# A change to a kernel

A Trainium2 kernel in Tile for eight cores. Each change is traced through the code before it is run; then its result is given, and at the end why.

## The inputs

From the reference program:

~~~python
kernel_name = 'mk_flamingo_gated_d1_seqx_r2_0164e8'
~~~

The reference program's inputs, by name, type and shape, before any split over the cores:

~~~text
x: bfloat16 [4, 2048, 512]
ctx_768: bfloat16 [4, 77, 384]
g_xattn: bfloat16 [1]
g_ffn: bfloat16 [1]
L0_xattn_Wq: bfloat16 [512, 1024]
L0_xattn_Wk: bfloat16 [384, 1024]
L0_xattn_Wv: bfloat16 [384, 1024]
L0_xattn_Wo: bfloat16 [1024, 512]
L0_xattn_bo: bfloat16 [512]
L0_ffn_W: bfloat16 [8, 512, 512]
L0_ffn_b: bfloat16 [8, 512]
L0_ffn_logits: bfloat16 [8]
L0_ffn_u: bfloat16 [8]
~~~

## The kernel

This version passes the check below.

~~~python
import math
from concourse import bass, mybir
from concourse.libnrt import ArmIdentity
from concourse.masks import make_identity
from concourse.kernels.custom_comms.operand import get_peer_info
ACT = mybir.ActivationFunctionType
ALU = mybir.AluOpType
AX = mybir.AxisListType
ENG = mybir.EngineType
BF = mybir.dt.bfloat16
F32 = mybir.dt.float32
U32 = mybir.dt.uint32
H, DH, J = 16, 64, 77
D, CD, ID = 512, 384, 1024
NT = 8
PW = 2 * J
UW = 8 * J
VS = 128 + PW
EPS = 1e-5
SCALE = 0.125
N_ARMS = 128
XG = (2, 2, 4)
HB = 2 * PW
def input_shard_spec():
    return {
        "x": (("core_a", "core_b"), "hbm", None),
        "ctx_768": (("core_a", "core_b"), None, None),
        "L0_xattn_Wq": (None, "hbm"),
        "L0_xattn_Wk": (None, "hbm"),
        "L0_xattn_Wv": (None, "hbm"),
        "L0_xattn_Wo": ("hbm", None),
    }
def _root_table():
    arms = [ArmIdentity(k, n=N_ARMS) for k in range(N_ARMS)]
    return {(a.node_id_4, a.logical): a.pa for a in arms}
def kernel(tc, ins, outs):
    nc = tc.nc
    ins = {k: (v[:] if len(v.shape) == 1 else v[tuple([slice(None)] * len(v.shape))]) for k, v in ins.items()}
    x, ctx = ins["x"], ins["ctx_768"]
    out = outs[0][:, :, :].flatten_outer_dims()
    xin = x.flatten_outer_dims().rearrange("(t p) d -> p t d", p=128)
    roots = _root_table()
    with (
        tc.sbuf_pool(name="const", bufs=1) as cp,
        tc.sbuf_pool(name="stat", bufs=6) as sp,
        tc.sbuf_pool(name="work", bufs=3) as wp,
        tc.psum_pool(name="psS", bufs=2) as psS,
        tc.psum_pool(name="psT", bufs=2) as psT,
        tc.psum_pool(name="psM", bufs=2) as psM,
        tc.collective(replica_groups=[list(range(8))],
                      shared_outs=[(recv := cp.tile([128, 7, NT, D], BF, name="recv"))[:],
                                   (aoth := cp.tile([128, 4, UW + 2], BF, name="aoth"))[:],
                                   (both := cp.tile([128, 5, D], BF, name="both"))[:]], sems=NT + 6) as cc,
        tc.manual_schedule(engines={ENG.PE, ENG.Activation, ENG.DVE, ENG.Pool}),
    ):
        ys = cp.tile([128, NT, D], BF, name="ys")
        x_t = [cp.tile([128, n, D], BF, name=f"xg{i}") for i, n in enumerate(XG)]
        x_sb = [x_t[i][:, j, :] for i, n in enumerate(XG) for j in range(n)]
        ctx_sb = cp.tile([J, CD], BF, name="ctx")
        wk = cp.tile([128, 3, 512], BF, name="wk")
        wq = [cp.tile([128, 4, 256], BF, name=f"wq{i}") for i in range(2)]
        wv = cp.tile([128, 3, 512], BF, name="wv")
        wo = cp.tile([128, 4, D], BF, name="wo")
        wf = cp.tile([128, 4, D], BF, name="wf")
        wfc = cp.tile([128, 4, D], BF, name="wfc")
        bf_bc = cp.tile([128, D], BF, name="bf_bc")
        bo_sb = cp.tile([1, D], BF, name="bo_sb")
        g_sb = cp.tile([128, 2], BF, name="g_sb")
        lu = cp.tile([1, 2, 8], BF, name="lu")
        def xload(i):
            t0 = sum(XG[:i])
            (nc.scalar if i == 2 else nc.sync).dma_start(x_t[i][:], xin[:, t0:t0 + XG[i], :])
        nc.scalar.dma_start(wk[:], ins["L0_xattn_Wk"].rearrange("(c p) n -> p c n", p=128))
        nc.scalar.preload_act_table_set("natural_log_exp_and_others")
        nc.scalar.dma_start(g_sb[:, 0:1], ins["g_xattn"].partition_broadcast(128))
        nc.scalar.dma_start(g_sb[:, 1:2], ins["g_ffn"].partition_broadcast(128))
        nc.scalar.dma_start(lu[:, 0, :], ins["L0_ffn_logits"].unsqueeze(0))
        nc.scalar.dma_start(lu[:, 1, :], ins["L0_ffn_u"].unsqueeze(0))
        nc.sync.dma_start(ctx_sb[:], ctx[0])
        for i in range(2):
            nc.sync.dma_start(wq[i][:], ins["L0_xattn_Wq"].rearrange("(c p) n -> p c n", p=128)
                              [:, :, i * 256:(i + 1) * 256])
        xload(0)
        nc.sync.dma_start(wv[:], ins["L0_xattn_Wv"].rearrange("(c p) n -> p c n", p=128))
        nc.sync.dma_start(bo_sb[:], ins["L0_xattn_bo"].unsqueeze(0))
        nc.sync.dma_start(wo[:], ins["L0_xattn_Wo"].rearrange("(c p) n -> p c n", p=128))
        xload(1)
        ident = cp.tile([128, 128], BF, name="ident")
        make_identity(nc, ident[:])
        kbd = cp.tile([128, 4, PW], BF, name="kbd")
        vz = cp.tile([128, 4 * VS], BF, name="vz")
        bown = cp.tile([128, 5, D], BF, name="bown")
        aown = cp.tile([128, 4, UW + 2], BF, name="aown")
        nc.gpsimd.memset(aown[:, :, UW:UW + 2], 1.0)
        ab, bb = [aown, aoth], [bown, both]
        wqT = cp.tile([128, 4, D], BF, name="wqT")
        xTs = [cp.tile([128, 4, 128], BF, name=f"xT{t}") for t in range(NT)]
        ctxT = cp.tile([128, 3, J], BF, name="ctxT")
        warm = cp.tile([128, 512], BF, name="warm")
        nc.vector.memset(warm[:].bitcast(U32), 0)
        epsb = cp.tile([128, 1], F32, name="epsb")
        nc.vector.memset(epsb[:], EPS)
        lnsc = cp.tile([128, 1], F32, name="lnsc")
        nc.vector.memset(lnsc[:], math.log(SCALE))
        nmean = cp.tile([128, 128], BF, name="nmean")
        nc.vector.memset(nmean[:], -1.0 / D)
        nc.vector.memset(kbd[:].bitcast(U32), 0)
        nc.vector.memset(vz[:].bitcast(U32), 0)
        NP = 4
        pbuf = []
        for i in range(NP):
            pb = cp.tile([128, 5 * 128], BF, name=f"pb{i}")
            nc.vector.memset(pb[:, UW:], 0.0)
            if i % 2 == 0:
                nc.vector.memset(pb[:, UW:UW + 1], 1.0)
            pbuf.append(pb)
        bsel = cp.tile([1, 128], BF, name="bsel")
        nc.vector.memset(bsel[:], 0.0)
        th = cp.tile([128, 2], F32, name="th")
        def gates(step):
            if step == 0:
                nc.scalar.activation(th[:], g_sb[:], ACT.Exp, scale=2.0)
                nc.gpsimd.tensor_scalar(th[:], th[:], 1.0, None, ALU.add)
            else:
                nc.vector.reciprocal(th[:], th[:])
                nc.gpsimd.tensor_scalar(th[:], th[:], -2.0, 1.0, ALU.mult, ALU.add)
                r = UW - 4 * 128
                nc.gpsimd.tensor_copy(bsel[:, r:r + 1], th[0:1, 0:1])
        sel = cp.tile([1, 64], F32, name="sel")
        lmax, lsum, gum, z, mx = sel[:, 0:1], sel[:, 1:2], sel[:, 8:16], sel[:, 16:24], sel[:, 24:32]
        ex = sel[:, 32:40]
        idx = cp.tile([1, 8], U32, name="idx")
        def expert(step):
            if step == 0:
                nc.vector.tensor_reduce(lmax, lu[:, 0, :], AX.X, ALU.max)
                nc.gpsimd.tensor_tensor(z, lu[:, 0, :], lmax.to_broadcast([1, 8]), ALU.subtract)
            elif step == 1:
                nc.scalar.activation(gum, lu[:, 1, :], ACT.Ln)
                nc.scalar.activation(ex, z, ACT.Exp)
                nc.scalar.activation(gum, gum, ACT.Ln, scale=-1.0)
            elif step == 2:
                nc.vector.tensor_reduce(lsum, ex, AX.X, ALU.add)
            elif step == 3:
                nc.scalar.activation(lsum, lsum, ACT.Ln)
                nc.gpsimd.tensor_tensor(z, z, lsum.to_broadcast([1, 8]), ALU.subtract)
                nc.gpsimd.tensor_tensor(z, z, gum, ALU.subtract)
            else:
                nc.vector.max(mx, z)
                nc.vector.max_index(idx[:], mx, z)
                e = nc.sync.value_load(idx[0:1, 0:1], min_val=0, max_val=7)
                nc.sync.dma_start(
                    wf[:], ins["L0_ffn_W"][bass.ds(e, 1), :, :].rearrange("o (c p) n -> p (o c) n", p=128))
                nc.sync.dma_start(
                    bf_bc[:], ins["L0_ffn_b"][bass.ds(e, 1), :].rearrange("o d -> (o d)").partition_broadcast(128))
        def warm_up(n):
            ps = psM.tile([128, 512], F32, tag="M", name="warm_ps")
            for _ in range(n):
                nc.tensor.matmul(ps[:], warm[:, 0:128], warm[:], start=True, stop=True)
        def stats(src, ag):
            st = sp.tile([128, 6], F32, tag="bst", name="bst")
            nc.vector.bn_stats(st[:], src)
            nc.vector.bn_aggr(ag, st[:])
        sx = cp.tile([128, NT], F32, name="sx")
        sxx = cp.tile([128, NT], F32, name="sxx")
        rs1 = cp.tile([128, NT], F32, name="rs1")
        junk = cp.tile([128, D], BF, name="junk")
        def ln1_sq(t):
            nc.scalar.activation(junk[:], x_sb[t], ACT.Square, accum_out=sxx[:, t:t + 1])
        def ln1_mean(t):
            s1 = sx[:, t:t + 1]
            nc.scalar.activation(s1, s_ps[t, 0][:, 1, HB:HB + 1], ACT.Square, scale=1.0 / D)
            nc.gpsimd.tensor_scalar(s1, s1, -1.0, EPS, ALU.mult, ALU.add)
        def ln1_rstd(t):
            rs = rs1[:, t:t + 1]
            nc.scalar.activation(rs, sxx[:, t:t + 1], ACT.Ln, bias=sx[:, t:t + 1], scale=1.0 / D)
            nc.scalar.activation(rs, rs, ACT.Exp, bias=lnsc[:], scale=-0.5)
        xT_ps = {}
        def xT(t):
            xT_ps[t] = psT.tile([128, 5, 128], BF, tag="T", name="xT_ps")
            for k in range(4):
                nc.tensor.transpose(xT_ps[t][:, k, :], x_sb[t][:, k * 128:(k + 1) * 128], ident[:])
        def xT_copy(t, eng=nc.scalar.copy):
            eng(xTs[t][:], xT_ps[t][:, 0:4, :])
        wm = cp.tile([128, 4], F32, name="wm")
        wm_ps = psS.tile([128, 2, 512], F32, tag="S", name="wm_ps")
        def wq_mean(j):
            for i in (2 * j, 2 * j + 1):
                for k in range(4):
                    nc.tensor.matmul(wm_ps[:, j, i:i + 1], wq[j][:, k, (i % 2) * 128:(i % 2 + 1) * 128],
                                     nmean[:, 0:1], start=k == 0, stop=k == 3)
            nc.vector.tensor_copy(wm[:, 2 * j:2 * j + 2], wm_ps[:, j, 2 * j:2 * j + 2])
        def wq_t(i):
            dst = wqT[:, i, :].rearrange("p (k r) -> p k r", k=4)
            for k0, k1 in ((0, 2), (2, 4)) if i == 3 else ((0, 4),):
                act = i % 2 and k0 == 0
                pool, tag = (psT, "T") if act else (psM, "M")
                ps = pool.tile([128, 5, 128], BF, tag=tag, name="wT_ps")
                for k in range(k0, k1):
                    nc.tensor.transpose(ps[:, k, :], wq[i // 2][:, k, (i % 2) * 128:(i % 2 + 1) * 128], ident[:])
                if act:
                    lo = nc.scalar.activation(dst[:, k0:k1], ps[:, k0:k1], ACT.Identity, bias=wm[:, i:i + 1])
                else:
                    hi = nc.vector.tensor_scalar(dst[:, k0:k1], ps[:, k0:k1], wm[:, i:i + 1], None, ALU.add)
            if i == 3:
                tc.declare_no_dep(hi.ins, lo.ins, reason="they use different columns")
        def afold(c):
            if c == 2:
                ps = [psM.tile([128, 512], F32, tag="M", name="a_ps") for _ in range(2)]
            else:
                a2 = psS.tile([128, 2, 512], F32, tag="S", name="a_ps")
                ps = [a2[:, 0, :], a2[:, 1, :]]
            for i in range(4):
                nc.tensor.matmul(ps[i // 2][:, (i % 2) * PW:(i % 2 + 1) * PW],
                                 wqT[:, i, c * 128:(c + 1) * 128], kbd[:, i, :], start=True, stop=True)
            lo = nc.scalar.copy(aown[:, c, 0:HB], ps[0][:, 0:HB])
            hi = nc.vector.tensor_copy(aown[:, c, HB:UW], ps[1][:, 0:HB])
            tc.declare_no_dep(hi.ins, lo.ins, reason="they use different banks and columns")
        def ctx_t():
            ct = psT.tile([128, 5, 128], BF, tag="T", name="cT_ps")
            for k in range(3):
                nc.tensor.transpose(ct[:, k, :J], ctx_sb[:, k * 128:(k + 1) * 128], ident[:J, :J])
            nc.vector.tensor_copy(ctxT[:], ct[:, 0:3, :J])
        def proj(w):
            ps = psT.tile([128, 320], F32, tag="T", name="kv_ps")
            for i in range(4):
                for k in range(3):
                    nc.tensor.matmul(ps[:, i * J:(i + 1) * J], w[:, k, i * 128:(i + 1) * 128],
                                     ctxT[:, k, :], start=k == 0, stop=k == 2)
            return ps[:, 0:4 * J].rearrange("p (i j) -> p i j", i=4)
        def kproj():
            src = proj(wk)
            lo = nc.scalar.copy(kbd[0:64, :, 0:J], src[0:64])
            hi = nc.vector.tensor_copy(kbd[64:128, :, J:PW], src[64:128])
            tc.declare_no_dep(hi.ins, lo.ins, reason="they use different partitions")
        def vproj():
            src = proj(wv)
            dst = vz[:].rearrange("p (i w) -> p i w", w=VS)
            lo = nc.scalar.mul(dst[0:64, :, 0:J], src[0:64], th[0:64, 0:1])
            hi = nc.vector.tensor_scalar(dst[64:128, :, J:PW], src[64:128], th[64:128, 0:1], None, ALU.mult)
            tc.declare_no_dep(hi.ins, lo.ins, reason="they use different partitions")
        def bfold(c):
            pool, tag = (psT, "T") if c % 2 else (psM, "M")
            ps = pool.tile([128, 512], F32, tag=tag, name="b_ps")
            prs = [i for i in (c - 1, c) if 0 <= i < 4]
            for n, i in enumerate(prs):
                w0 = i * 256 + (c - i) * 128
                nc.tensor.matmul(ps[:], vz[:, w0:w0 + 128], wo[:, i, :],
                                 start=n == 0, stop=n == len(prs) - 1 and c < 4)
            if c == 4:
                nc.tensor.matmul(ps[:], bsel[:], bo_sb[:], start=False, stop=True)
            if c in (0, 1, 3):
                nc.vector.tensor_copy(bown[:, c, :], ps[:])
            else:
                nc.scalar.copy(bown[:, c, :], ps[:])
        def swap(dst, src, sem):
            for arm in tc.SwitchCoreId([ENG.Pool], n=N_ARMS):
                pi = get_peer_info(arm.pa, roots[(arm.node_id_4, arm.logical ^ 1)])
                cc.remote_dma(dst[:], src[:], remote_sem=sem, pid=pi.peer_pid,
                              routing_id=pi.peer_routing_id, dma_engine_mask=pi.peer_dma_mask)
                back = get_peer_info(roots[(arm.node_id_4, arm.logical ^ 1)], arm.pa)
                cc.wait_inc(sem, bin(back.peer_dma_mask).count("1"), acquire=[dst[:]])
        s_ps, pes, sms, pbs, pts, o_ps, x2s, x2Ts, x2ps = {}, {}, {}, {}, {}, {}, {}, {}, {}
        def s_mm(t, u):
            ps = s_ps[t, u] = psS.tile([128, 2, 512], F32, tag="S", name="s_ps")
            for k in range(4):
                for b in range(2):
                    n = HB + 1 if (u, b) == (0, 1) else HB
                    nc.tensor.matmul(ps[:, b, 0:n], xTs[t][:, k, :], ab[u][:, k, b * HB:b * HB + n],
                                     start=k == 0, stop=False, skip_group_check=True)
        nms, p_ps = {}, {}
        def s_max(t, u):
            nm = nms[t, u] = sp.tile([128, 8], BF, tag="nm", name="nm")
            sv = s_ps[t, u][:, :, 0:2 * PW]
            nc.vector.tensor_reduce(nm[:], sv.rearrange("p b (h j) -> p b h j", j=J), AX.X, ALU.max,
                                    negate=True)
        def s_sub(t, u):
            for b in range(2):
                nc.tensor.matmul(s_ps[t, u][:, b, 0:2 * PW], ident[:],
                                 nms[t, u][:, 4 * b:4 * b + 4].unsqueeze(2).to_broadcast([128, 4, J]),
                                 start=False, stop=True, skip_group_check=True)
        diffs = {}
        def s_sub_dve(t, u):
            df = diffs[t, u] = wp.tile([128, UW], F32, tag="df", name="df")
            nc.vector.tensor_tensor(df[:].rearrange("p (b h j) -> p b h j", b=2, j=J),
                                    s_ps[t, u][:, :, 0:2 * PW].rearrange("p b (h j) -> p b h j", j=J),
                                    nms[t, u][:].rearrange("p (b h) -> p b h", b=2).unsqueeze(3)
                                    .to_broadcast([128, 2, 4, J]), ALU.add)
        def s_exp(t, u):
            pe = pes[t, u] = wp.tile([128, UW], BF, tag="pe", name="pe")
            if (t, u) in diffs:
                nc.scalar.activation(pe[:], diffs[t, u][:], ACT.Exp, scale=rs1[:, t:t + 1])
                return
            nc.scalar.activation(pe[:].rearrange("p (b n) -> p b n", b=2), s_ps[t, u][:, :, 0:2 * PW],
                                 ACT.Exp, scale=rs1[:, t:t + 1])
        def s_sum(t, u):
            sm = sms[t, u] = sp.tile([128, 8], F32, tag="sm", name="sm")
            nc.vector.tensor_reduce(sm[:], pes[t, u][:].rearrange("p (h j) -> p h j", j=J), AX.X, ALU.add)
        def s_rec(t, u):
            nc.vector.reciprocal(sms[t, u][:], sms[t, u][:])
        def s_norm(t, u):
            pb = pbs[t, u] = pbuf[2 * (t % 2) + u]
            eng = nc.vector if (t, u) == (NT - 1, 1) else nc.gpsimd
            eng.tensor_tensor(pb[:, 0:UW].rearrange("p (h j) -> p h j", j=J),
                                    pes[t, u][:].rearrange("p (h j) -> p h j", j=J),
                                    sms[t, u][:].unsqueeze(2).to_broadcast([128, 8, J]), ALU.mult)
        def p_t(t, u):
            pt = psT.tile([128, 5, 128], BF, tag="T", name="pT_ps")
            for c in range(5):
                nc.tensor.transpose(pt[:, c, :], pbs[t, u][:, c * 128:(c + 1) * 128], ident[:])
            p_ps[t, u] = pt
        def p_copy(t, u):
            pts[t, u] = wp.tile([128, 5, 128], BF, tag="pts", name="pts")
            nc.scalar.copy(pts[t, u][:], p_ps[t, u][:])
        def out_mm(t, u, cs=range(5)):
            if u == 0:
                if t < NT - 1:
                    o_ps[t] = psM.tile([128, 512], F32, tag="M", name="o_ps")
            if t == NT - 1:
                for c in cs:
                    for b in range(2):
                        nc.tensor.matmul(o_ps[t][:, b, 0:256], pts[t, u][:, c, :],
                                         bb[u][:, c, b * 256:b * 256 + 256], start=False, stop=u == 1 and c == 4,
                                         skip_group_check=True)
                return
            for c in cs:
                nc.tensor.matmul(o_ps[t][:], pts[t, u][:, c, :], bb[u][:, c, :], start=u == 0 and c == 0,
                                 stop=u == 1 and c == 4)
        r2s, x1bs, f_ps = {}, {}, {}
        def resid(t):
            x2s[t] = wp.tile([128, D], BF, tag="x2", name="x1")
            nc.vector.tensor_tensor(x2s[t][:], o_ps[t][:], x_sb[t], ALU.add)
        ag2 = {}
        def ln2_stats(t):
            ag2[t] = sp.tile([128, 2], F32, tag="bag", name="bag")
            stats(x2s[t][:], ag2[t][:])
        def ln2_rstd(t):
            r = r2s[t] = sp.tile([128, 1], F32, tag="rs", name="rs")
            nc.scalar.activation(r[:], ag2[t][:, 1:2], ACT.Ln, bias=epsb[:])
            nc.scalar.activation(r[:], r[:], ACT.Exp, scale=-0.5)
        def add_bias(t):
            x1bs[t] = wp.tile([128, D], F32, tag="x1b", name="x1b")
            nc.gpsimd.tensor_tensor(x1bs[t][:], x2s[t][:], bf_bc[:], ALU.add)
        def x2_t(t):
            x2ps[t] = psT.tile([128, 5, 128], BF, tag="T", name="x2T_ps")
            for k in range(4):
                nc.tensor.transpose(x2ps[t][:, k, :], x2s[t][:, k * 128:(k + 1) * 128], ident[:])
        def x2_copy(t):
            x2Ts[t] = wp.tile([128, 4, 128], BF, tag="x2T", name="x2T")
            nc.scalar.copy(x2Ts[t][:], x2ps[t][:, 0:4, :])
        def ffn_mm(t):
            f_ps[t] = psM.tile([128, 512], F32, tag="M", name="f_ps")
            for k in range(4):
                nc.tensor.matmul(f_ps[t][:], x2Ts[t][:, k, :], wfc[:, k, :], start=k == 0, stop=k == 3)
        def ffn_add(t):
            nc.vector.scalar_tensor_tensor(ys[:, t, :], f_ps[t][:], r2s[t][:, 0:1], x1bs[t][:], ALU.mult, ALU.add)
        rows = out[1024:, :].rearrange("(s t p) d -> p s t d", s=7, t=NT)
        def send(t):
            cuts = {NT - 1: (1, 4, 6, 7, 8), NT - 2: (1, 4, 8)}.get(t, (1, 8))
            slots = {NT - 1: (NT - 1, NT + 2, NT + 3, NT + 4), NT - 2: (NT - 2, NT + 5)}.get(t, (t,))
            groups = [(lo, hi, cc.sems[k]) for lo, hi, k in zip(cuts, cuts[1:], slots)]
            for arm in tc.SwitchCoreId([ENG.Pool, ENG.SP], n=N_ARMS):
                r = arm.logical % 8
                root = roots[(arm.node_id_4, arm.logical - r)]
                if r:
                    pi = get_peer_info(arm.pa, root)
                    (sem,) = [g[2] for g in groups if g[0] <= r < g[1]]
                    cc.remote_dma(recv[:, r - 1, t, :], ys[:, t, :], remote_sem=sem,
                                  pid=pi.peer_pid, routing_id=pi.peer_routing_id,
                                  dma_engine_mask=pi.peer_dma_mask)
                else:
                    if t == 0:
                        cc.wait_entry_barrier(synchronizes=[recv[:]])
                    nc.sync.dma_start(out[t * 128:(t + 1) * 128, :], ys[:, t, :])
                    for lo, hi, sem in groups:
                        inc = 0
                        for s in range(lo, hi):
                            src = roots[(arm.node_id_4, arm.logical + s)]
                            inc += bin(get_peer_info(src, arm.pa).peer_dma_mask).count("1")
                        cc.wait_inc(sem, inc, acquire=[recv[:, lo - 1:hi - 1, t, :]])
                    for lo, hi, sem in groups:
                        nc.sync.dma_start(rows[:, lo - 1:hi - 1, t, :], recv[:, lo - 1:hi - 1, t, :])
        warm_up(6)
        ctx_t()
        warm_up(1)
        kproj()
        wq_mean(0)
        wq_t(0)
        wq_t(1)
        wq_mean(1)
        wq_t(2)
        wq_t(3)
        xT(0)
        xT_copy(0, nc.vector.tensor_copy)
        gates(0)
        for c in range(4):
            afold(c)
            if c == 2:
                gates(1)
        swap(aoth, aown, cc.sems[NT])
        vproj()
        s_mm(0, 0)
        ln1_sq(0)
        ln1_mean(0)
        ln1_rstd(0)
        xT(1)
        s_max(0, 0)
        xT_copy(1)
        expert(0)
        bfold(0)
        bfold(1)
        s_sub(0, 0)
        s_exp(0, 0)
        expert(1)
        bfold(2)
        s_sum(0, 0)
        s_rec(0, 0)
        s_norm(0, 0)
        expert(2)
        expert(3)
        bfold(3)
        bfold(4)
        xload(2)
        swap(both, bown, cc.sems[NT + 1])
        s_mm(0, 1)
        xT(2)
        s_max(0, 1)
        s_sub_dve(0, 1)
        expert(4)
        p_t(0, 0)
        p_copy(0, 0)
        s_mm(1, 0)
        s_exp(0, 1)
        ln1_sq(1)
        ln1_mean(1)
        xT_copy(2)
        wmean = cp.tile([128, D], BF, name="wmean")
        def wf_mean():
            ps = psM.tile([128, 512], F32, tag="M", name="wf_ps")
            for k in range(4):
                nc.tensor.matmul(ps[:], nmean[:], wf[:, k, :], start=k == 0, stop=k == 3)
            nc.scalar.mul(wmean[:], ps[:], th[:, 1:2])
        def wf_scale():
            nc.vector.tensor_scalar(wfc[:], wf[:], th[:, 1:2], None, ALU.mult)
        def wf_center():
            nc.gpsimd.tensor_scalar(bf_bc[:], bf_bc[:], th[:, 1:2], None, ALU.mult)
            for k in range(4):
                (nc.gpsimd if k == 3 else nc.vector).tensor_tensor(wfc[:, k, :], wfc[:, k, :], wmean[:], ALU.add)
        def do(f, t, *a):
            if 0 <= t < NT:
                f(t, *a)
        def last_resid(t):
            o_ps[t] = psS.tile([128, 2, 512], F32, tag="S", name="o7_ps")
            for b in range(2):
                nc.tensor.matmul(o_ps[t][:, b, 0:256], ident[:], x_sb[t][:, b * 256:b * 256 + 256],
                                 start=True, stop=False, skip_group_check=True)
        def tail(t):
            x1 = x2s[t] = wp.tile([128, D], BF, tag="x2", name="x1")
            xt = x2Ts[t] = wp.tile([128, 4, 128], BF, tag="x2T", name="x2T")
            for b in range(2):
                cols = slice(b * 256, b * 256 + 256)
                if b:
                    hi = nc.vector.tensor_copy(x1[:, cols], o_ps[t][:, 1, 0:256])
                    tc.declare_no_dep(hi.ins, lo.ins, reason="they use different columns")
                else:
                    lo = nc.scalar.copy(x1[:, cols], o_ps[t][:, 0, 0:256])
            for b in range(2):
                ps = psT.tile([128, 5, 128], BF, tag="T", name="x2T_ps")
                for k in (2 * b, 2 * b + 1):
                    nc.tensor.transpose(ps[:, k, :], x1[:, k * 128:(k + 1) * 128], ident[:])
                nc.scalar.copy(xt[:, 2 * b:2 * b + 2, :], ps[:, 2 * b:2 * b + 2, :])
            add_bias(t)
            ln2_stats(t)
            ln2_rstd(t)
            fs = []
            for b in range(2):
                f = psM.tile([128, 512], F32, tag="M", name="f_ps")
                fs.append(f)
            for k0 in (0, 2):
                for b in range(2):
                    for k in (k0, k0 + 1):
                        nc.tensor.matmul(fs[b][:, 0:256], xt[:, k, :], wfc[:, k, b * 256:b * 256 + 256],
                                         start=k == 0, stop=k == 3)
            for b in range(2):
                cols = slice(b * 256, b * 256 + 256)
                nc.vector.scalar_tensor_tensor(ys[:, t, cols], fs[b][:, 0:256], r2s[t][:, 0:1],
                                               x1bs[t][:, cols], ALU.mult, ALU.add)
            send(t)
        for t in range(NT - 1):
            if t:
                s_mm(t + 1, 0)
                ln1_mean(t + 1)
                resid(t - 1)
            else:
                s_max(t + 1, 0)
            s_sum(t, 1)
            s_rec(t, 1)
            s_norm(t, 1)
            if t:
                add_bias(t - 1)
                s_max(t + 1, 0)
            s_sub_dve(t + 1, 0)
            do(ln2_stats, t - 1)
            out_mm(t, 0)
            ln1_rstd(t + 1)
            do(x2_t, t - 1)
            do(x2_copy, t - 1)
            s_exp(t + 1, 0)
            do(xT, t + 3)
            s_mm(t + 1, 1)
            s_sum(t + 1, 0)
            s_rec(t + 1, 0)
            s_norm(t + 1, 0)
            if t == 0:
                wf_scale()
            p_t(t, 1)
            p_copy(t, 1)
            if t == 0:
                wf_mean()
            do(xT_copy, t + 3)
            do(ln1_sq, t + 2)
            do(ln2_rstd, t - 1)
            do(ffn_mm, t - 1)
            s_max(t + 1, 1)
            last = t == NT - 2
            if not last:
                s_sub_dve(t + 1, 1)
            do(ffn_add, t - 1)
            do(send, t - 1)
            if t == 0:
                wf_center()
            out_mm(t, 1, range(3))
            if last:
                s_sub(t + 1, 1)
            out_mm(t, 1, range(3, 5))
            s_exp(t + 1, 1)
            p_t(t + 1, 0)
            p_copy(t + 1, 0)
        t = NT - 1
        resid(t - 1)
        add_bias(t - 1)
        last_resid(t)
        x2_t(t - 1)
        x2_copy(t - 1)
        out_mm(t, 0)
        s_sum(t, 1)
        s_rec(t, 1)
        s_norm(t, 1)
        p_t(t, 1)
        p_copy(t, 1)
        ln2_stats(t - 1)
        ln2_rstd(t - 1)
        ffn_mm(t - 1)
        ffn_add(t - 1)
        send(t - 1)
        out_mm(t, 1)
        tail(t)
~~~

## The check

Each version is built for the chip and then run in the instruction-level simulator with its race detector on. The run must end, and the outputs must be finite and agree with the reference within bounds. A version can fail by a data race, a semaphore race, a deadlock, NaN or inf, wrong values, a read of memory that it has not written, or a refusal by the build. The simulator fills memory that was never written with NaN and refuses most reads of bytes that still belong to an earlier tile. Tile gives a tile its slot at its first write; tiles of one tag take their slots in the order in which the code first writes them, while other ready work may be reordered; a deadlock over slots is found when the kernel is built.

## Change 1, to the kernel above

~~~diff
--- before.py
+++ after.py
@@ -299,10 +299,10 @@
             nc.vector.reciprocal(sms[t, u][:], sms[t, u][:])
         def s_norm(t, u):
             pb = pbs[t, u] = pbuf[2 * (t % 2) + u]
-            eng = nc.vector if (t, u) == (NT - 1, 1) else nc.gpsimd
+            eng, op = (nc.vector, ALU.mult) if (t, u) == (NT - 1, 1) else (nc.gpsimd, ALU.divide)
             eng.tensor_tensor(pb[:, 0:UW].rearrange("p (h j) -> p h j", j=J),
                                     pes[t, u][:].rearrange("p (h j) -> p h j", j=J),
-                                    sms[t, u][:].unsqueeze(2).to_broadcast([128, 8, J]), ALU.mult)
+                                    sms[t, u][:].unsqueeze(2).to_broadcast([128, 8, J]), op)
         def p_t(t, u):
             pt = psT.tile([128, 5, 128], BF, tag="T", name="pT_ps")
             for c in range(5):
@@ -413,13 +413,11 @@
         expert(1)
         bfold(2)
         s_sum(0, 0)
-        s_rec(0, 0)
         s_norm(0, 0)
         expert(2)
         expert(3)
         bfold(3)
         bfold(4)
-        xload(2)
         swap(both, bown, cc.sems[NT + 1])
         s_mm(0, 1)
         xT(2)
@@ -430,9 +428,10 @@
         p_copy(0, 0)
         s_mm(1, 0)
         s_exp(0, 1)
+        s_max(1, 0)
         ln1_sq(1)
         ln1_mean(1)
-        xT_copy(2)
+        xload(2)
         wmean = cp.tile([128, D], BF, name="wmean")
         def wf_mean():
             ps = psM.tile([128, 512], F32, tag="M", name="wf_ps")
@@ -490,28 +489,26 @@
                 s_mm(t + 1, 0)
                 ln1_mean(t + 1)
                 resid(t - 1)
-            else:
-                s_max(t + 1, 0)
             s_sum(t, 1)
-            s_rec(t, 1)
             s_norm(t, 1)
             if t:
                 add_bias(t - 1)
                 s_max(t + 1, 0)
-            s_sub_dve(t + 1, 0)
+                s_sub_dve(t + 1, 0)
             do(ln2_stats, t - 1)
             out_mm(t, 0)
             ln1_rstd(t + 1)
+            if t == 0:
+                s_sub(1, 0)
             do(x2_t, t - 1)
             do(x2_copy, t - 1)
             s_exp(t + 1, 0)
+            if t == 0:
+                xT_copy(2)
             do(xT, t + 3)
             s_mm(t + 1, 1)
             s_sum(t + 1, 0)
-            s_rec(t + 1, 0)
             s_norm(t + 1, 0)
-            if t == 0:
-                wf_scale()
             p_t(t, 1)
             p_copy(t, 1)
             if t == 0:
@@ -527,6 +524,7 @@
             do(ffn_add, t - 1)
             do(send, t - 1)
             if t == 0:
+                wf_scale()
                 wf_center()
             out_mm(t, 1, range(3))
             if last:
~~~

### Trace

1. The diff, hunk by hunk.
 - `s_norm`: every Pool call becomes `ALU.divide` by `sms`; the call for (7, 1) stays on DVE with `ALU.mult`. It touches `pe`, `sm` and `pbuf`.
 - Prologue: `s_rec(0, 0)` goes, and `xload(2)` leaves its place before `swap(both, ...)`.
 - Before the loop: `s_max(1, 0)` is added after `s_exp(0, 1)`. `xT_copy(2)` is removed, and `xload(2)` is placed after `ln1_mean(1)`.
 - Loop head: the `else: s_max` and `s_rec(t, 1)` go. `s_sub_dve(t + 1, 0)` runs only for t ≥ 1. At t = 0 `s_sub(1, 0)` goes on PE after `ln1_rstd(1)`, and `xT_copy(2)` follows `s_exp(1, 0)`. `s_rec(t + 1, 0)` goes. This touches psS, psT and the tags `df` and `nm`.
 - `wf_scale()` moves from before `p_t(0, 1)` to just before `wf_center()`.

2. Is each sum inverted exactly once? In the loop t = 0..6, `s_norm(t, 1)` covers (0,1)..(6,1) and `s_norm(t + 1, 0)` covers (1,0)..(7,0); (0,0) is in the prologue. All 15 are on Pool and divide a raw sum, since no `s_rec` for them remains. For (7, 1) the tail keeps `s_sum(t, 1)`, `s_rec(t, 1)`, `s_norm(t, 1)` with t = 7: a reciprocal, then a multiply on DVE. The pairing is exact, with no double inversion.

3. Is the divide legal and finite? The operands are `pe` (bf16, SBUF), `sm` (fp32, SBUF, broadcast over J = 77) and `pb` (bf16, SBUF). GpSimd cannot reach PSUM by the Trainium skill's PSUM page, and none of the three is in PSUM. The shapes [128, 8, 77] match those of the multiply. The skill describes a hardware divide for the Vector engine and does not say which ALU operations a Pool `tensor_tensor` takes; this stays a residual risk. On value: the row maximum, rounded to bf16, is subtracted, so each sum holds at least one exponential of a small rounding difference times `rs1`. It is positive and not near zero. The quotient equals the earlier product up to rounding.

4. Who orders Pool behind the sum? `s_sum` writes `sm` on DVE and `s_norm` reads the same tile on Pool. Tile tracks that read-after-write and emits a semaphore. Tag `sm` has 6 buffers, first written in the unchanged order (0,0), (0,1), (1,0), and so on. It closes.

5. Does the late `xload(2)` leave a read without data? XG = (2, 2, 4), so `x_t[2]` holds tiles 4..7. The first readers are `xT(4)` at t = 1 through `do(xT, t + 3)`, and `ln1_sq(4)` at t = 2. Prologue and t = 0 readers use `x_sb[0..3]`, from groups 0 and 1. The load is written into the code before the loop, under the same name, so the readers wait for its DMA. It sits in the ACT stream after `ln1_mean(1)` and waits for no data itself. No fault.

6. Can `s_max(1, 0)` in its new place block? DVE reaches it after `s_max(0, 1)`, `s_sub_dve(0, 1)` and `expert(4)`. It needs `s_mm(1, 0)`, which on PE follows `p_t(0, 0)`; that needs `s_norm(0, 0)` on Pool, placed before the Pool arithmetic of `expert(3)` and the second `swap`. `s_mm(1, 0)` takes the psS slot of `s_ps[0,0]`, freed by `s_exp(0, 0)`. None of these needs a later DVE instruction. `expert(4)` needs `z` from Pool, again ahead of `swap(both, ...)`. `ln1_mean(1)` on ACT reads bank 1 of the same tile; Tile serializes two engines on a bank, and `s_max` comes first in code. So ACT waits for DVE, and DVE waits for no ACT work behind it. Closed.

7. Does `s_sub(1, 0)` add to the right partial sums? `s_mm(1, 0)` has `start=k == 0` and leaves the group open: bank 0 columns 0..307, bank 1 columns 0..308. `s_sub` writes columns 0..307 of each bank with `start=False`. Between them PE runs only `out_mm(0, 0)`, whose `o_ps[0]` is a psM tile in another bank, so no `first_mm` clears the bits. By the skill's PSUM page a write without `first_mm` adds where bits are set, and `s_mm` set them. The result is S − max.

8. Does `s_sub` damage the mean column? `ln1_mean(1)` reads bank 1 column 308, which `s_sub` does not write; it precedes `s_sub` in code and PE waits for that ACT read. `nms[1, 0]` is written by `s_max(1, 0)` before the read. Clean.

9. Does `s_exp(1, 0)` take the right source? With t = 0 the guarded `s_sub_dve(t + 1, 0)` is skipped, so `(1, 0)` is absent from `diffs` and the PSUM branch runs. `rs1[:, 1:2]` comes from `ln1_rstd(1)`, earlier on ACT. For t = 1..6 `s_sub_dve(t + 1, 0)` follows `s_max(t + 1, 0)` under `if t:`, and `diffs` is present. Tag `df` loses one user and keeps its order.

10. psS slots now: `s_ps[0,1]` is released by `s_sub_dve(0, 1)` and is taken by `s_mm(1, 1)`. `s_ps[1,0]` is held until `s_exp(1, 0)`; its slot is wanted by `s_mm(2, 0)` at t = 1, after that ACT instruction. At t = 1, `s_mm(3, 0)` does not yet exist, so no third live tile arises. Later trips are unchanged. No cycle.

11. psT with `xT_copy(2)` late: `xT(2)` takes slot A, `p_t(0, 0)` slot B (freed by `p_copy(0, 0)`). The next is `xT(3)`, which takes B, free since `p_copy(0, 0)`; A is wanted back from `xT_copy(2)` by `p_t(0, 1)`. ACT order is `ln1_rstd(1)`, `s_exp(1, 0)`, `xT_copy(2)`; `s_exp(1, 0)` needs `s_sub(1, 0)`, which PE issues before `xT(3)`. `out_mm(0, 0)` ahead of it needs `pts[0,0]`, already copied, and `bown`. So PE reaches `s_sub`, ACT frees A, and PE goes on. Had `s_sub` followed `p_t(0, 1)` there would be a cycle; it precedes it. `p_t(0, 1)` takes A after `xT_copy(2)`, and `p_t(1, 0)` takes A again after `p_copy(0, 1)`. Closed.

12. The first reader of `xTs[2]` is `s_mm(2, 0)` at t = 1, after `xT_copy(2)` at t = 0. Written in time.

13. `wf_scale` late: it writes `wfc` from `wf` and `th`. `wf_mean` reads `wf`, not `wfc`. `wf_center` reads `wfc` directly after, on DVE and, for k = 3, on Pool. `ffn_mm(0)` runs at t = 1. The psM tile `wf_ps` is still freed by `nc.scalar.mul(wmean...)`, which needs no DVE work after `s_max`. DVE waits there for the `wf` DMA, issued by SP after `expert(4)`. Closed.

14. Remaining state: `swap` and `send` keep their semaphores and their order on Pool. `pbuf` reuse, for example pb0 by `s_norm(2, 0)` after `p_t(0, 0)`, is as written. No buffer grows.

15. Weighing: no ordering, slot or value fault was found. The riskiest access is `s_sub(1, 0)` with the delayed `xT_copy(2)`, closed by PE issuing `s_sub(1, 0)` before `p_t(0, 1)`. The open doubt is whether the builder takes `ALU.divide` on Pool. The forecast is a pass.

Verdict before the run: it passes the check (chance of passing: 80 in 100).

### Result

The version was refused by the build.

~~~text
AssertionError: tensor_tensor on nc.gpsimd: divide with in0 dt.bfloat16, in1 dt.float32 and out dt.bfloat16 has no Pool-engine datapath: with a floating-point out the Pool engine runs only pow, or add, subtract and mult on floating-point inputs (neuron-cc: NCC_IBIR766 "the Pool engine only supports pow/add/subtract/mult for float TensorTensor", or NCC_IXCG966 / NCC_IXCG083 when in0 is a 32- or 64-bit integer); use nc.vector.tensor_tensor
~~~

## Trying a fix

The message settles the doubt left open by steps 3 and 15. In `s_norm` the change gives the Pool branch `ALU.divide`: in0 is `pe` (bfloat16), in1 is `sms` (float32), out is `pbuf` (bfloat16). Pool has no divide for a floating-point out. All 15 calls except (7, 1) take it, so another operand would not help. The repair chosen supplies the reciprocal and a Pool multiply. Calling `s_rec` inside `s_norm` serves all 16 calls from one place, so the tail's separate `s_rec(t, 1)` must go, or (7, 1) would be inverted twice. A multiply on DVE, as for (7, 1), would also avoid Pool, but would move the wide normalization there.

~~~diff
--- before.py
+++ after.py
@@ -300,8 +300,9 @@
         def s_norm(t, u):
             pb = pbs[t, u] = pbuf[2 * (t % 2) + u]
-            eng, op = (nc.vector, ALU.mult) if (t, u) == (NT - 1, 1) else (nc.gpsimd, ALU.divide)
+            s_rec(t, u)
+            eng = nc.vector if (t, u) == (NT - 1, 1) else nc.gpsimd
             eng.tensor_tensor(pb[:, 0:UW].rearrange("p (h j) -> p h j", j=J),
                                     pes[t, u][:].rearrange("p (h j) -> p h j", j=J),
-                                    sms[t, u][:].unsqueeze(2).to_broadcast([128, 8, J]), op)
+                                    sms[t, u][:].unsqueeze(2).to_broadcast([128, 8, J]), ALU.mult)
         def p_t(t, u):
             pt = psT.tile([128, 5, 128], BF, tag="T", name="pT_ps")
@@ -542,5 +543,4 @@
         out_mm(t, 0)
         s_sum(t, 1)
-        s_rec(t, 1)
         s_norm(t, 1)
         p_t(t, 1)
~~~

Each sum is inverted once on DVE directly after `s_sum`, then multiplied by the operation that the passing kernel used. Tile orders the Pool read behind the reciprocal. No tile or buffer is added. The refusal hid the rest of the change: `s_max(1, 0)`, `s_sub(1, 0)`, the late `xT_copy(2)`, `xload(2)` and `wf_scale`. PE issues `s_sub(1, 0)` before `p_t(0, 1)` needs the psT slot held until `xT_copy(2)`, and the other waits point backwards, so a pass is likely. Chance of passing: 90 in 100.

The patched version passed the check.

The run confirms that `s_rec` inside `s_norm`, followed by the Pool multiply, builds and that the moved lines pass with it; the patched version was not run on a chip. The patch cures the fault for the check and gives up the divide that was to replace reciprocal and multiply. Restoring `s_rec` before each `s_norm` call is another place to mend. A divide on DVE stayed untried, and no run tested a moved line alone.

## Why change 1 failed

The rule is the message's own: a Pool `tensor_tensor` with a floating-point output has a datapath for pow, or for add, subtract and mult on floating-point inputs, and the build checks this for each call. `s_norm(0, 0)` is the first such call in code order, so it is the likely one. Before the change, `ALU.mult` on Pool lay inside that set, and the inversion was a separate `nc.vector.reciprocal` in `s_rec`.

On a chip. The build refuses this version, so no program exists and nothing reaches a chip.

The trace in hindsight. Step 3 went wrong in its weighing. It named the legality of the divide and left it as "a residual risk"; step 15 repeated the doubt and still forecast a pass, at 80. Operand memory, shapes and finiteness were checked, while the operation, the one new thing on that engine, was not settled.

The printed code gave a warning: the passing kernel's Pool `tensor_tensor` calls use only `ALU.mult`, `ALU.add` and `ALU.subtract`, and both plain reciprocals, in `gates` and `s_rec`, go to `nc.vector.reciprocal`. The Trainium skill's Vector engine page also describes the iterative divide as hardware of that engine. Neither proves a refusal, but both should have lowered the chance.

The patched version keeps the moves of steps 5 to 13.

To carry over. When a change gives a Pool `tensor_tensor` with a floating-point output a new ALU operation, check that operation against the engine's floating-point set (pow, add, subtract, mult, by the message) with the operands' dtypes. Operand memory and shapes do not settle it.
